# Epilogue x loads and output stores moved from the sync stream to the scalar stream

A Trainium2 kernel in raw Bass, reviewed for correctness before it was run.

## The reference

~~~python
import numpy as np
import jax
import jax.numpy as jnp
def _softmax(x, axis=-1):
    return jax.nn.softmax(x, axis=axis)
def _gelu(x):
    return jax.nn.gelu(x, approximate=True)
def _silu(x):
    return jax.nn.silu(x)
def _sigmoid(x):
    return jax.nn.sigmoid(x)
def _layernorm(x, axis=-1, eps=1e-05):
    m = jnp.mean(x, axis=axis, keepdims=True)
    v = jnp.var(x, axis=axis, keepdims=True)
    return (x - m) / jnp.sqrt(v + eps)
def _scatter_add(tgt, idx, src, axis=0):
    return tgt.at[idx].add(src)
def _segment_sum(src, seg, n):
    return jax.ops.segment_sum(src, seg, n)
kernel_name = 'mk_adj_resnorm_d1_adj_r2_fc2b85'
def setup_inputs(seed: int=0):
    np.random.seed(seed)
    _w = jnp.asarray
    def _rec_inputs():
        import jax
        import jax.numpy as jnp
        _gk = jax.random.key(seed)
        x = -0.000929 + 1 * jax.random.normal(jax.random.fold_in(_gk, 1), (8192, 128), jnp.float32)
        _a = jax.random.bernoulli(jax.random.fold_in(_gk, 2), 0.000488281, (8192, 8192))
        _a = jnp.logical_or(_a, jnp.eye(8192, dtype=bool))
        _af = _a.astype(jnp.float32)
        _af = _af * jax.random.uniform(jax.random.fold_in(_gk, 3), (8192, 8192), jnp.float32, 0.05, 1)
        adj = _af
        return (x, adj)
    x, adj = _rec_inputs()
    def _L0_gnn_setup():
        import jax, jax.numpy as jnp
        import numpy as np
        N, D = (4096, 128)
        key = jax.random.key(seed)
        k1, k2 = jax.random.split(key)
        h = jax.random.normal(k1, (N, D), dtype=jnp.float32)
        adj = jax.random.uniform(k2, (N, N), dtype=jnp.float32)
        I = jnp.eye(N, dtype=jnp.float32)
        lambda_ = jnp.array(1.0, dtype=jnp.float32)
        return {'h': h, 'adj': adj, 'I': I, 'lambda_': lambda_}
    _L0_gnn_all = _L0_gnn_setup()
    _L0_gnn_in = {k: v for k, v in _L0_gnn_all.items() if k in ('lambda_',)}
    del _L0_gnn_all
    return {'x': x, 'adj': adj, 'L0_gnn_lambda_': _L0_gnn_in['lambda_']}
def reference(x, adj, L0_gnn_lambda_):
    import jax
    import jax.numpy as jnp
    def _L0_gnn_ref(h, adj, I, lambda_):
        import jax, jax.numpy as jnp
        import numpy as np
        N, D = (4096, 128)
        lambda_max = 1.0 + jax.nn.relu(lambda_)
        alpha = (2.0 * lambda_max - 2.0) / lambda_max
        beta = 2.0 / lambda_max
        Ak = alpha * I + beta * adj
        row_sum = Ak.sum(axis=1)
        d_inv_sqrt = jnp.power(row_sum, -0.5)
        d_inv_sqrt = jnp.where(jnp.isinf(d_inv_sqrt), 0.0, d_inv_sqrt)
        A = d_inv_sqrt[:, None] * Ak * d_inv_sqrt[None, :]
        return A @ h
    eye = jnp.eye(8192, dtype=adj.dtype)
    x = _layernorm(x + _L0_gnn_ref(x, adj, eye, L0_gnn_lambda_), axis=-1)
    return x
_drawn_inputs = setup_inputs
def setup_inputs(seed=0):
    import zlib
    import numpy as np
    out = dict(_drawn_inputs(seed))
    spreads = {}
    factors = {}
    for name, (base, spread) in spreads.items():
        noise = np.random.default_rng([zlib.crc32(name.encode()), seed]).standard_normal(out[name].shape)
        drawn = base * np.exp(spread * noise) if base else spread * noise
        out[name] = jnp.asarray(drawn.astype(out[name].dtype))
    for name, factor in factors.items():
        out[name] = (out[name] * factor).astype(out[name].dtype)
    return out
~~~

## The kernel before

This version deadlocked:

~~~text
DeadlockException: Deadlock detected!
simulate(): machine quiescent with 32 timeline(s) still parked — deadlock:
  core 0 I-4496: parked on SemWait { wait: SyncWait { sync_type: semaphore, id: 108, ant_name: Some("gathered"), wait_mode: sem_ge_imm, wait_value: Some(245), wait_reg: None }, receive_overhead_ns: 12 }
  core 0 I-7033: parked on SemWait { wait: SyncWait { sync_type: semaphore, id: 125, ant_name: Some("own_scaled"), wait_mode: sem_ge_imm, wait_value: Some(1), wait_reg: None }, receive_overhead_ns: 7 }
  core 0 I-7035: parked on DeviceAcquire { device: Engine { engine: DVE, component: WAIT_STAGE }, role: OTHER, parts: DeviceParts { mask: 65535, mode: 0 } }
  core 0 I-7036: parked on DeviceAcquire { device: Engine { engine: DVE, component: WAIT_STAGE }, role: OTHER, parts: DeviceParts { mask: 65535, mode: 0 } }
  core 0 I-7037: parked on DeviceAcquire { device: Engine { engine: DVE, component: WAIT_STAGE }, role: OTHER, parts: DeviceParts { mask: 65535, mode: 0 } }
  core 0 I-7038: parked on DeviceAcquire { device: Engine { engine: DVE, component: WAIT_STAGE }, role: OTHER, parts: DeviceParts { mask: 65535, mode: 0 } }
  core 0 I-7040: parked on DeviceAcquire { device: Engine { engine: DVE, component: WAIT_STAGE }, role: OTHER, parts: DeviceParts { mask: 65535, mode: 0 } }
  core 0 I-7041: parked on DeviceAcquire { device: Engine { engine: DVE, component: WAIT_STAGE }, role: OTHER, parts: DeviceParts { mask: 65535, mode: 0 } }
[cut]
~~~

~~~python
from contextlib import ExitStack
import concourse.bass as bass
from concourse import mybir
ALU = mybir.AluOpType
ACT = mybir.ActivationFunctionType
AX = mybir.AxisListType
F32 = mybir.dt.float32
P = 128
K = 4
W = P * K
D = 128
EPS = 1e-5
BAND = 3
RING = 6
LANES = 4
BANKS = 4
TURN_LAG = 2
SUMS = 2
def gnn_resnorm(nc, x, adj, lam, out):
    N = x.shape[0]
    NP = N // W
    LAST = NP - 1
    adj_rows = adj.rearrange("c r p f -> (c r p) f")
    x_rows = x.rearrange("(r p k) d -> (r p) (k d)", p=P, k=K)
    out_rows = out.rearrange("(r p k) d -> (r p) (k d)", p=P, k=K)
    class Step:
        def __init__(self, t, before):
            self.t = t
            self.held = [t] + [r for r in range(t - BAND, t) if r >= 0] if t >= 0 else []
            self.pairs = max(0, LAST - (t + 1 + BAND))
            self.tail = LAST - t - self.pairs
            self.again = max(0, t - BAND)
            self.width = 2 if t >= 0 else 1
            if before is None:
                self.load0 = self.ring0 = self.prod0 = self.sum0 = 0
            else:
                self.load0, self.ring0, self.prod0, self.sum0 = before.ends
            w, cols = self.width, self.width - 1
            self.load_tail = self.load0 + w * self.pairs
            self.ring_tail = self.ring0 + w * self.pairs
            self.load_again = self.load_tail + w * self.tail
            self.ring_again = self.ring_tail + cols * self.tail
            self.prod_pairs = self.prod0 + len(self.held)
            self.prod_tail = self.prod_pairs + cols * self.pairs
            self.prod_again = self.prod_tail + cols * self.tail
            self.sum_tail = self.sum0 + w * self.pairs
            self.sum_end = self.sum_tail + w * self.tail
            self.ends = (self.load_again + self.again, self.ring_again + self.again,
                         self.prod_again + self.again, self.sum_end)
            self.after_row = min(2, self.again) if t < LAST else 0
    steps = []
    for t in range(-1, NP):
        steps.append(Step(t, steps[-1] if steps else None))
    final = steps[-1]
    def repeat(eng, count, unroll, body, first=0, apart=0):
        for s in range(first, first + apart):
            body(s, s, 0)
        first, count = first + apart, count - apart
        full = count // unroll
        if full >= 2:
            with eng.Fori(0, full) as i:
                for j in range(unroll):
                    body(i * unroll + (first + j), first + j, i)
        else:
            full = 0
        for s in range(first + full * unroll, first + count):
            body(s, s, 0)
    with ExitStack() as ctx:
        def sb(name, shape):
            return ctx.enter_context(nc.sbuf_tensor(name, shape, F32))
        def ps(name, shape):
            return ctx.enter_context(nc.psum_tensor(name, shape, F32))
        def sem(name):
            return ctx.enter_context(nc.semaphore(name))
        acc = sb("acc", [P, NP * W])
        part = sb("part", [P, NP * W])
        ring = sb("ring", [P, RING * K * W])
        held = sb("held", [P, (BAND + 1) * (BAND + 2) // 2 * K * W])
        block_sum = sb("block_sum", [P, SUMS * W])
        xin = sb("xin", [P, 2, W])
        y = sb("y", [P, 2, W])
        ones = sb("ones", [P, 1])
        neg_half = sb("neg_half", [P, K])
        ident = sb("ident", [P, P])
        lam_sb = sb("lam_sb", [P, 1])
        coef = sb("coef", [P, 8])
        alpha, beta = coef[:, 4:5], coef[:, 3:4]
        rs = sb("rs", [P, 5, K])
        d_all = sb("d_all", [P, NP * K])
        d_sq = sb("d_sq", [P, NP * K])
        own = sb("own", [P, NP * K])
        nbr = sb("nbr", [P, NP * K])
        stats = sb("stats", [P, 2, K, 6])
        mv = sb("mv", [P, 2, K, 2])
        rstd = sb("rstd", [P, 2, K])
        var_eps = sb("var_eps", [P, 2, K])
        shift = sb("shift", [P, 2, K])
        nmean = sb("nmean", [P, 2, K])
        prod = ps("prod", [P, BANKS * 512])
        row_ps = ps("row_ps", [P, 512])
        turned = ps("turned", [P, 2, 512])
        lane = [sem(f"load_lane{j}") for j in range(LANES)]
        ring_free = sem("ring_free")
        summed = sem("summed")
        part_added = sem("part_added")
        multiplied = sem("multiplied")
        gathered = sem("gathered")
        row_summed = sem("row_summed")
        pow_asked = sem("pow_asked")
        pow_done = sem("pow_done")
        y_ready = sem("y_ready")
        x_loaded = [sem(f"x_loaded{j}") for j in range(2)]
        lam_loaded = sem("lam_loaded")
        pool_set = sem("pool_set")
        ident_set = sem("ident_set")
        dve_chain = sem("dve_chain")
        pool_chain = sem("pool_chain")
        scales_ready = sem("scales_ready")
        xe_loaded = [sem(f"xe_loaded{j}") for j in range(2)]
        transposed = sem("transposed")
        nbr_scaled = sem("nbr_scaled")
        own_scaled = sem("own_scaled")
        stats_done = sem("stats_done")
        norm_ready = sem("norm_ready")
        normed = sem("normed")
        stored = [sem(f"stored{j}") for j in range(2)]
        def slot(q):
            return ring[:, bass.ds((q % RING) * (K * W), K * W)]
        def held_slot(r, c):
            d = c - r
            s = d * (d + 1) // 2 + c % (d + 1)
            return held[:, s * K * W:(s + 1) * K * W]
        def adj_block(c, r):
            return adj_rows[bass.ds((c * NP + r) * P, P), :]
        def bank(m):
            return prod[:, bass.ds((m % BANKS) * 512, 512)]
        def sum_buf(e):
            return block_sum[:, bass.ds((e % SUMS) * W, W)]
        def panel(t, r):
            return t[:, bass.ds(r * W, W)]
        def wait_load(eng, base, per, unroll, i, extra=0):
            value = base // LANES + 1 + extra + i * (per * unroll // LANES)
            if not isinstance(value, int) or value > 0:
                eng.wait_ge(lane[base % LANES], value * 16)
        def pair_unroll(w):
            return LANES // w
        def epilogue_rows():
            return final.held + list(range(final.again))
        def result(e):
            return out_buf[:, (e % 2) * W:(e % 2 + 1) * W]
        out_buf = held[:, 0:2 * W]
        mixed = held[:, 2 * W:4 * W]
        own_x = held[:, 4 * W:6 * W]
        def store(sp, e):
            r = epilogue_rows()[e]
            sp.wait_ge(normed, e + 1)
            sp.dma_start(out_rows[r * P:(r + 1) * P, :], result(e)).then_inc(stored[e % 2], 16)
        block = ctx.enter_context(nc.Block())
        @block.sync
        def _(sp):
            sp.dma_start(lam_sb[:, :], lam[0:1, 0:1].to_broadcast([P, 1])).then_inc(lam_loaded, 16)
            def load(dst, src, n, per, unroll, i):
                wait_load(sp, n, per, unroll, i, extra=-1)
                sp.dma_start(dst, src).then_inc(lane[n % LANES], 16)
            def load_ring(q, qbase, src, n, per, unroll, i):
                if qbase >= RING:
                    sp.wait_ge(ring_free, q - (RING - 1))
                load(slot(q), src, n, per, unroll, i)
            for st in steps:
                t, w = st.t, st.width
                u = pair_unroll(w)
                def pair(s, base, i):
                    n, q = st.load0 + w * base, st.ring0 + w * s
                    qb = st.ring0 + w * base
                    load_ring(q, qb, adj_block(LAST - s, t + 1), n, w, u, i)
                    if t >= 0:
                        load_ring(q + 1, qb + 1, adj_block(t, s + (t + 1)), n + 1, w, u, i)
                repeat(sp, st.pairs, u, pair, apart=RING if t < 0 else 0)
                for s in range(st.tail):
                    n, q = st.load_tail + w * s, st.ring_tail + s
                    c = LAST - st.pairs - s
                    if t >= 0 and s == 0:
                        sp.wait_ge(multiplied, st.prod_pairs)
                    load(held_slot(t + 1, c), adj_block(c, t + 1), n, 0, 0, 0)
                    if t >= 0:
                        load_ring(q, q, adj_block(t, t + 1 + st.pairs + s), n + 1, 0, 0, 0)
                def again(s, base, i):
                    load_ring(st.ring_again + s, st.ring_again + base, adj_block(t, s),
                              st.load_again + base, 1, LANES, i)
                repeat(sp, st.again, LANES, again)
            for e, r in enumerate(epilogue_rows()):
                if e >= 2:
                    sp.wait_ge(own_scaled, e - 1)
                else:
                    sp.wait_ge(y_ready, NP)
                sp.dma_start(xin[:, e % 2, :], x_rows[r * P:(r + 1) * P, :]).then_inc(xe_loaded[e % 2], 16)
                if e >= 2:
                    store(sp, e - 2)
            store(sp, NP - 2)
            store(sp, NP - 1)
            for j in range(2):
                sp.wait_ge(stored[j], 16 * (NP // 2))
        @block.tensor
        def _(pe):
            def product(rhs, m, mbase, t):
                if mbase >= BANKS:
                    pe.wait_ge(gathered, m - (BANKS - 1))
                for k in range(K):
                    mm = pe.matmul(bank(m), y[:, t % 2, k * D:(k + 1) * D], rhs[:, k * W:(k + 1) * W],
                                   start=(k == 0), stop=(k == K - 1))
                mm.then_inc(multiplied, 1)
            def row_sums(r, sums):
                pe.wait_ge(part_added, sums)
                for k in range(K):
                    mm = pe.matmul(row_ps[:, k:k + 1], part[:, r * W + k:(r + 1) * W:K], ones[:, :],
                                   start=True, stop=True)
                mm.then_inc(row_summed, 1)
            def turn(e):
                r = epilogue_rows()[e]
                pe.wait_ge(gathered, final.prod0 + e + 1)
                if e == 0:
                    pe.wait_ge(ident_set, 1)
                if e >= 2:
                    pe.wait_ge(nbr_scaled, e - 1)
                for k in range(K):
                    mm = pe.transpose(turned[:, e % 2, k * P:(k + 1) * P],
                                      acc[:, r * W + k:(r + 1) * W:K], ident[:, :])
                mm.then_inc(transposed, 1)
            pe.wait_ge(pool_set, 1)
            for st in steps:
                t, w = st.t, st.width
                u = pair_unroll(w)
                if t >= 0:
                    pe.wait_ge(y_ready, t + 1)
                    for j, r in enumerate(st.held):
                        product(held_slot(r, t), st.prod0 + j, st.prod0 + j, t)
                    def pair(s, base, i):
                        wait_load(pe, st.load0 + w * base + 1, w, u, i)
                        product(slot(st.ring0 + 1 + w * s), st.prod_pairs + s, st.prod_pairs + base, t)
                    repeat(pe, st.pairs, u, pair, apart=BANKS - 1 if t == 0 else 0)
                    for s in range(st.tail):
                        wait_load(pe, st.load_tail + w * s + 1, 0, 0, 0)
                        product(slot(st.ring_tail + s), st.prod_tail + s, st.prod_tail + s, t)
                if t == LAST:
                    break
                def again(s, base, i):
                    wait_load(pe, st.load_again + base, 1, LANES, i)
                    product(slot(st.ring_again + s), st.prod_again + s, st.prod_again + base, t)
                repeat(pe, st.again - st.after_row, LANES, again)
                row_sums(t + 1, st.sum_end)
                repeat(pe, st.after_row, LANES, again, first=st.again - st.after_row)
            for e in range(NP + TURN_LAG):
                if len(final.held) <= e < NP:
                    s = e - len(final.held)
                    wait_load(pe, final.load_again + s, 0, 0, 0)
                    product(slot(final.ring_again + s), final.prod0 + e, final.prod0 + e, LAST)
                if e >= len(final.held):
                    for f in range(e - TURN_LAG if e > len(final.held) else 0, e - TURN_LAG + 1):
                        turn(f)
        @block.vector
        def _(dve):
            link_count = [0]
            def link(ins):
                link_count[0] += 1
                ins.then_inc(dve_chain, 1)
                dve.wait_ge(dve_chain, link_count[0])
            link(nc.vector.memset(ones[:, :], 1.0))
            dve.wait_ge(lam_loaded, 16)
            link(nc.vector.tensor_scalar(coef[:, 0:1], lam_sb[:, :], 0.0, 1.0, ALU.max, ALU.add))
            link(nc.vector.reciprocal(coef[:, 1:2], coef[:, 0:1]))
            link(nc.vector.tensor_scalar(coef[:, 2:3], coef[:, 0:1], 2.0, -2.0, ALU.mult, ALU.add))
            link(nc.vector.tensor_scalar(beta, coef[:, 1:2], 2.0, None, ALU.mult))
            link(nc.vector.tensor_tensor(alpha, coef[:, 2:3], coef[:, 1:2], ALU.mult))
            dve.wait_ge(pool_set, 1)
            def block_sums(src, e, ebase, done=None):
                if ebase >= SUMS:
                    dve.wait_ge(part_added, e - (SUMS - 1))
                nc.vector.tensor_reduce(sum_buf(e), src.rearrange("p (k i) -> p i k", k=K), AX.X,
                                        ALU.add).then_inc(summed, 1)
            def free_slots(sums, count):
                dve.wait_ge(summed, sums)
                dve.sem_inc(ring_free, count)
            def gather(m, r):
                nc.vector.tensor_tensor(panel(acc, r), panel(acc, r), bank(m), ALU.add).then_inc(gathered, 1)
            def scale_x(r):
                dve.wait_ge(row_summed, r + 1)
                link(nc.vector.tensor_scalar(rs[:, 0, :], row_ps[:, 0:K], beta, alpha, ALU.mult, ALU.add))
                link(nc.vector.tensor_scalar(rs[:, 1, :], rs[:, 0, :], 0.0, None, ALU.is_equal))
                nc.vector.tensor_tensor(rs[:, 2, :], rs[:, 0, :], rs[:, 1, :], ALU.add).then_inc(pow_asked, 1)
                link(nc.vector.tensor_scalar(rs[:, 3, :], rs[:, 1, :], -1.0, 1.0, ALU.mult, ALU.add))
                dve.wait_ge(pow_done, r + 1)
                d = d_all[:, r * K:(r + 1) * K]
                link(nc.vector.tensor_tensor(d, rs[:, 4, :], rs[:, 3, :], ALU.mult))
                dve.wait_ge(x_loaded[r % 2], 16 * (r // 2 + 1))
                nc.vector.tensor_tensor(y[:, r % 2, :].rearrange("p (k d) -> p k d", k=K),
                                        xin[:, r % 2, :].rearrange("p (k d) -> p k d", k=K),
                                        d.unsqueeze(2).to_broadcast([P, K, D]), ALU.mult).then_inc(y_ready, 1)
            for st in steps[:-1]:
                t, w = st.t, st.width
                u = pair_unroll(w)
                for j, r in enumerate(st.held):
                    dve.wait_ge(multiplied, st.prod0 + j + 1)
                    gather(st.prod0 + j, r)
                def pair(s, base, i):
                    n, q, e = st.load0 + w * base, st.ring0 + w * s, st.sum0 + w * s
                    eb = st.sum0 + w * base
                    wait_load(dve, n, w, u, i)
                    block_sums(slot(q), e, eb)
                    if t >= 0:
                        wait_load(dve, n + 1, w, u, i)
                        block_sums(slot(q + 1), e + 1, eb + 1)
                        dve.wait_ge(multiplied, st.prod_pairs + s + 1)
                        free_slots(e + 2, 2)
                        gather(st.prod_pairs + s, s + (t + 1))
                    else:
                        free_slots(e + 1, 1)
                repeat(dve, st.pairs, u, pair, apart=SUMS if t < 0 else 0)
                for s in range(st.tail):
                    n, q, e = st.load_tail + w * s, st.ring_tail + s, st.sum_tail + w * s
                    c = LAST - st.pairs - s
                    wait_load(dve, n, 0, 0, 0)
                    block_sums(held_slot(t + 1, c), e, e)
                    if t >= 0:
                        wait_load(dve, n + 1, 0, 0, 0)
                        block_sums(slot(q), e + 1, e + 1)
                        dve.wait_ge(multiplied, st.prod_tail + s + 1)
                        free_slots(e + 2, 1)
                        gather(st.prod_tail + s, t + 1 + st.pairs + s)
                def again(s, base, i):
                    dve.wait_ge(multiplied, st.prod_again + s + 1)
                    dve.sem_inc(ring_free, 1)
                    gather(st.prod_again + s, s)
                repeat(dve, st.again - st.after_row, LANES, again)
                scale_x(t + 1)
                repeat(dve, st.after_row, LANES, again, first=st.again - st.after_row)
            dve.wait_ge(y_ready, NP)
            nc.vector.tensor_scalar(nbr[:, :], d_all[:, :], beta, None, ALU.mult)
            link(nc.vector.tensor_tensor(d_sq[:, :], d_all[:, :], d_all[:, :], ALU.mult))
            nc.vector.tensor_scalar(own[:, :], d_sq[:, :], alpha, 1.0, ALU.mult, ALU.add).then_inc(scales_ready, 1)
            def panel_stats(e):
                b = e % 2
                dve.wait_ge(nbr_scaled, e + 1)
                dve.wait_ge(own_scaled, e + 1)
                if e >= 2:
                    dve.wait_ge(norm_ready, e - 1)
                m = mixed[:, b * W:(b + 1) * W]
                link(nc.vector.tensor_tensor(m, m, own_x[:, b * W:(b + 1) * W], ALU.add))
                for k in range(K):
                    ins = nc.vector.bn_stats(stats[:, b, k, :], m[:, k * D:(k + 1) * D])
                link(ins)
                for k in range(K):
                    ins = nc.vector.bn_aggr(mv[:, b, k, :], stats[:, b, k, :])
                ins.then_inc(stats_done, 1)
            lag = TURN_LAG + 1
            for e in range(NP + lag):
                if e < NP:
                    dve.wait_ge(multiplied, final.prod0 + e + 1)
                    if e >= len(final.held):
                        dve.sem_inc(ring_free, 1)
                    gather(final.prod0 + e, epilogue_rows()[e])
                if e >= lag:
                    panel_stats(e - lag)
        @block.gpsimd
        def _(pool):
            link_count = [0]
            def link(ins):
                link_count[0] += 1
                ins.then_inc(pool_chain, 1)
                pool.wait_ge(pool_chain, link_count[0])
            nc.gpsimd.memset(part[:, :], 0.0)
            nc.gpsimd.memset(neg_half[:, :], -0.5)
            link(nc.gpsimd.memset(ident[:, :], 0.0))
            nc.gpsimd.affine_select(out=ident[:, :], in_=ident[:, :], compare_op=ALU.not_equal, fill=1.0,
                                    base=0, pattern=[[-1, P]], channel_multiplier=1).then_inc(ident_set, 1)
            nc.gpsimd.memset(acc[:, :], 0.0).then_inc(pool_set, 1)
            pool.wait_ge(pool_set, 1)
            def add_sums(e, ebase, r):
                pool.wait_ge(summed, e + 1)
                if ebase >= 1:
                    pool.wait_ge(part_added, e)
                nc.gpsimd.tensor_tensor(panel(part, r), panel(part, r), sum_buf(e),
                                        ALU.add).then_inc(part_added, 1)
            for st in steps[:-1]:
                t, w = st.t, st.width
                def pair(s, base, i):
                    e = st.sum0 + w * s
                    add_sums(e, st.sum0 + w * base, t + 1)
                    if t >= 0:
                        add_sums(e + 1, st.sum0 + w * base + 1, s + (t + 1))
                repeat(pool, st.pairs + st.tail, 2, pair, apart=1 if t < 0 else 0)
                pool.wait_ge(pow_asked, t + 2)
                nc.gpsimd.tensor_tensor(rs[:, 4, :], rs[:, 2, :], neg_half[:, :], ALU.pow).then_inc(pow_done, 1)
            def norm_scales(e):
                b = e % 2
                pool.wait_ge(stats_done, e + 1)
                if e >= 2:
                    pool.wait_ge(normed, e - 1)
                nc.gpsimd.tensor_scalar(nmean[:, b, :], mv[:, b, :, 0], -1.0, None, ALU.mult)
                link(nc.gpsimd.tensor_scalar(var_eps[:, b, :], mv[:, b, :, 1], EPS, None, ALU.add))
                link(nc.gpsimd.tensor_tensor(rstd[:, b, :], var_eps[:, b, :], neg_half[:, :], ALU.pow))
                nc.gpsimd.tensor_tensor(shift[:, b, :], nmean[:, b, :], rstd[:, b, :],
                                        ALU.mult).then_inc(norm_ready, 1)
            pool.wait_ge(scales_ready, 1)
            pool.wait_ge(multiplied, final.prod_pairs)
            for e in range(NP + 1):
                if e < NP:
                    r, b = epilogue_rows()[e], e % 2
                    pool.wait_ge(xe_loaded[b], 16 * (e // 2 + 1))
                    if e >= 2:
                        pool.wait_ge(stats_done, e - 1)
                    nc.gpsimd.tensor_tensor(
                        own_x[:, b * W:(b + 1) * W].rearrange("p (k d) -> p k d", k=K),
                        xin[:, b, :].rearrange("p (k d) -> p k d", k=K),
                        own[:, r * K:(r + 1) * K].unsqueeze(2).to_broadcast([P, K, D]),
                        ALU.mult).then_inc(own_scaled, 1)
                if e >= 1:
                    norm_scales(e - 1)
        @block.scalar
        def _(act):
            for r in range(NP):
                if r >= 2:
                    act.wait_ge(y_ready, r - 1)
                act.dma_start(xin[:, r % 2, :], x_rows[r * P:(r + 1) * P, :]).then_inc(x_loaded[r % 2], 16)
            act.wait_ge(scales_ready, 1)
            act.wait_ge(multiplied, final.prod_pairs)
            for e in range(NP + 2):
                if e < NP:
                    r, b = epilogue_rows()[e], e % 2
                    act.wait_ge(transposed, e + 1)
                    for k in range(K):
                        ins = nc.scalar.activation(mixed[:, b * W + k * D:b * W + (k + 1) * D],
                                                   turned[:, b, k * P:(k + 1) * P], ACT.Copy,
                                                   scale=nbr[:, r * K + k:r * K + k + 1])
                    ins.then_inc(nbr_scaled, 1)
                if e >= 2:
                    f, b = e - 2, e % 2
                    act.wait_ge(norm_ready, f + 1)
                    if f >= 2:
                        act.wait_ge(stored[b], 16 * (f // 2))
                    for k in range(K):
                        ins = nc.scalar.activation(result(f)[:, k * D:(k + 1) * D],
                                                   mixed[:, b * W + k * D:b * W + (k + 1) * D], ACT.Identity,
                                                   bias=shift[:, b, k:k + 1], scale=rstd[:, b, k:k + 1])
                    ins.then_inc(normed, 1)
def kernel(x, adj, L0_gnn_lambda_):
    import numpy as np
    import concourse.bacc as bacc
    from concourse.bass_utils import run_bass_kernel_spmd
    x, adj, lam = np.asarray(x), np.asarray(adj), np.asarray(L0_gnn_lambda_)
    NP = x.shape[0] // W
    blocks = adj.reshape(NP, W, NP, P, K).transpose(2, 0, 3, 4, 1).reshape(NP, NP, P, K * W)
    arrays = {"x_dram": np.ascontiguousarray(x), "adj_dram": np.ascontiguousarray(blocks),
              "lam_dram": np.ascontiguousarray(lam.reshape(1, 1))}
    nc = bacc.Bacc("TRN2", target_bir_lowering=False, num_devices=1)
    args = [nc.dram_tensor(n, a.shape, mybir.dt.from_np(a.dtype), kind="ExternalInput").ap()
            for n, a in arrays.items()]
    out = nc.dram_tensor("out_dram", x.shape, F32, kind="ExternalOutput").ap()
    gnn_resnorm(nc, *args, out)
    r = run_bass_kernel_spmd(nc, [arrays], core_ids=[0])
    return r.results[0]["out_dram"]
~~~

## The change

The previous version stopped because the sync engine could reach the epilogue's x loads only after the last ring loads. Those loads needed slots that the vector engine frees behind work depending on the same x panels. The change leaves the sync stream with the `lam_sb` load and the adjacency loads only. The scalar engine now prefetches each epilogue x panel one iteration ahead, stores each normalised panel right after producing it, and waits for the last stores.

~~~diff
--- before.py
+++ after.py
@@ -150,12 +150,8 @@
             return out_buf[:, (e % 2) * W:(e % 2 + 1) * W]
         out_buf = held[:, 0:2 * W]
         mixed = held[:, 2 * W:4 * W]
         own_x = held[:, 4 * W:6 * W]
-        def store(sp, e):
-            r = epilogue_rows()[e]
-            sp.wait_ge(normed, e + 1)
-            sp.dma_start(out_rows[r * P:(r + 1) * P, :], result(e)).then_inc(stored[e % 2], 16)
         block = ctx.enter_context(nc.Block())
         @block.sync
         def _(sp):
             sp.dma_start(lam_sb[:, :], lam[0:1, 0:1].to_broadcast([P, 1])).then_inc(lam_loaded, 16)
@@ -187,20 +183,8 @@
                 def again(s, base, i):
                     load_ring(st.ring_again + s, st.ring_again + base, adj_block(t, s),
                               st.load_again + base, 1, LANES, i)
                 repeat(sp, st.again, LANES, again)
-            for e, r in enumerate(epilogue_rows()):
-                if e >= 2:
-                    sp.wait_ge(own_scaled, e - 1)
-                else:
-                    sp.wait_ge(y_ready, NP)
-                sp.dma_start(xin[:, e % 2, :], x_rows[r * P:(r + 1) * P, :]).then_inc(xe_loaded[e % 2], 16)
-                if e >= 2:
-                    store(sp, e - 2)
-            store(sp, NP - 2)
-            store(sp, NP - 1)
-            for j in range(2):
-                sp.wait_ge(stored[j], 16 * (NP // 2))
         @block.tensor
         def _(pe):
             def product(rhs, m, mbase, t):
                 if mbase >= BANKS:
@@ -420,11 +404,19 @@
             for r in range(NP):
                 if r >= 2:
                     act.wait_ge(y_ready, r - 1)
                 act.dma_start(xin[:, r % 2, :], x_rows[r * P:(r + 1) * P, :]).then_inc(x_loaded[r % 2], 16)
+            def load_x(e):
+                r = epilogue_rows()[e]
+                if e >= 2:
+                    act.wait_ge(own_scaled, e - 1)
+                act.dma_start(xin[:, e % 2, :], x_rows[r * P:(r + 1) * P, :]).then_inc(xe_loaded[e % 2], 16)
             act.wait_ge(scales_ready, 1)
+            load_x(0)
             act.wait_ge(multiplied, final.prod_pairs)
             for e in range(NP + 2):
+                if e + 1 < NP:
+                    load_x(e + 1)
                 if e < NP:
                     r, b = epilogue_rows()[e], e % 2
                     act.wait_ge(transposed, e + 1)
                     for k in range(K):
@@ -441,8 +433,13 @@
                         ins = nc.scalar.activation(result(f)[:, k * D:(k + 1) * D],
                                                    mixed[:, b * W + k * D:b * W + (k + 1) * D], ACT.Identity,
                                                    bias=shift[:, b, k:k + 1], scale=rstd[:, b, k:k + 1])
                     ins.then_inc(normed, 1)
+                    r = epilogue_rows()[f]
+                    act.wait_ge(normed, f + 1)
+                    act.dma_start(out_rows[r * P:(r + 1) * P, :], result(f)).then_inc(stored[b], 16)
+            for j in range(2):
+                act.wait_ge(stored[j], 16 * (NP // 2))
 def kernel(x, adj, L0_gnn_lambda_):
     import numpy as np
     import concourse.bacc as bacc
     from concourse.bass_utils import run_bass_kernel_spmd
~~~

## The check

The check is the build for the chip, then a run in the instruction-level simulator with its race detector on. The run must end, and the outputs must be finite and agree with the reference within bounds. The ways it can end:

A. it passes
B. a data race: two accesses to the same memory (SBUF, PSUM or DRAM) that nothing orders, a PSUM bank conflict among them
C. a semaphore race: a wait that different increments can meet, or an increment or clear that is not ordered with a wait and can change what the wait sees
D. deadlock or hang: instructions wait on each other for ever, whether the build finds the cycle, the simulator stops, or the run times out
E. NaN or inf turns up in an output or on the way
F. wrong values: finite, but they differ from the reference by more than the check allows
G. a read of memory that was never written or still holds another tile's data, or an access out of bounds
H. the build refuses the kernel: no space, an operand or instruction that the hardware rules do not allow, or a check of the builder such as low-precision accumulation
I. the chip stops the program with an error

## The review, before the run

Sizes: N = 8192, so NP = 16 and LAST = 15. The final step has `held` = [15, 12, 13, 14], `again` = 12, `final.prod0` = 240 and `final.prod_pairs` = 244. The epilogue runs 16 panels over two-deep buffers.

**Old cycle.** DVE stopped in `panel_stats(0)` on `own_scaled`, while SP sat in ring loads ahead of the x loads. `load_x(0)` now follows `scales_ready`, so Pool can raise `own_scaled` without SP. This cycle is gone.

**New cycles.**
- ACT trip e calls `load_x(e + 1)`, which waits for `own_scaled` >= e. Pool raises that in its trip e-1, which needs at most `stats_done` >= e-1 (from `norm_scales(e-2)`).
- DVE trip e runs `panel_stats(e-3)`, which needs ACT trip e-3. That trip needs turn(e-3), issued in PE trip e-1 (turns 0 to 2 in trip 4), and it needs gather e-3.
- ACT's `norm_ready` >= f+1 comes after its own `nbr_scaled` increment for e = f+2.
- No cycle found.

**xin.** The first epilogue loads follow `scales_ready`, which DVE raises after `dve.wait_ge(y_ready, NP)`, so the old readers are finished. Later loads wait for the `own_scaled` of panel e-2. Safe.

**DMA semaphores.** `xe_loaded[b]` and `stored[b]` each have one transfer in flight. Panel f waits for `stored[b]` >= 16*(f//2), and the end waits for 128, which is 8 stores of 16. Safe.

**Output.** ACT waits for `normed` >= f+1 before its DMA, and reuse of `result(f)` waits for `stored`. Safe.

**turned, prod.** `turn(e)` waits for `nbr_scaled` >= e-1, and the two halves are separate banks. `product` waits for `gathered` >= m-3 over four banks. Safe.

**held aliases.** `out_buf` and `mixed` lie in held slot 0, and `own_x` lies in slot 1. The last product from slot 0 is m = 240. ACT and Pool both wait for `multiplied` >= 244. Safe.

**own_x, stats, mv, rstd, shift.** `stats_done` >= e-1, `norm_ready` >= e-1 and `normed` >= e-1 guard reuse. Safe.

**mixed: the least trusted place.** It has two buffers, `mixed = held[:, 2 * W:4 * W]`, and three users per panel:
1. ACT writes the scaled transpose and raises `nbr_scaled`.
2. DVE adds `own_x` in place and reads the sum in `bn_stats`.
3. ACT reads it again for `result(f)` with f = e-2.

In ACT's trip e the write for panel e comes before the read for panel e-2, and both use b = e % 2. At e = 2 ACT writes `mixed[0]` after two waits:
- `own_scaled` >= 2 (inside `load_x(3)`) comes from Pool's trip 1, before `norm_scales(0)`. It implies no `stats_done`.
- `transposed` >= 3 comes from `turn(2)`, which needs `gathered` >= 243 and `nbr_scaled` >= 1. Neither is behind `panel_stats(0)`.

DVE's add and `bn_stats` on `mixed[0]` for panel 0 start once `nbr_scaled` >= 1. Nothing orders them against ACT's panel 2 write. No wait on `stats_done` exists in the scalar stream.

The same holds at e = 3. By then ACT has seen only `norm_ready` >= 1 and `own_scaled` >= 3, which imply `panel_stats(0)` but not `panel_stats(1)`.

In the other direction, DVE's in-place add for panel 2 is unordered with ACT's read of `mixed[0]` for f = 0. DVE needs only `nbr_scaled` >= 3, `own_scaled` >= 3 and `norm_ready` >= 1, and none of these follows `normed` 1.

Even with lucky timing the values would be wrong. `result(0)` would normalise panel 2's data with panel 0's `rstd` and `shift`. Panels f = 0 to 13 are affected; only f = 14 and 15 have no later write.

The earlier run could not expose this, because DVE parked before touching `mixed`. A repair needs the normalise block of trip e ahead of its scaling block, or a third buffer with a wait on the earlier reader.

**Numerics and layout.** The stride-4 transposes restore the `(r p k) d` order. `bn_aggr` gives mean and variance per 128-wide row, and eps precedes the power. Fine. The changed calls use operand forms that already built.

The detector should report unordered accesses to `mixed` before any output comparison.

A 2%, B 86%, C 2%, D 3%, E 0.5%, F 5%, G 0.5%, H 0.5%, I 0.5%

Forecast: B

## The result

The version failed with a data race.

~~~text
RaceCondition: Single-core race (core 0)
WRITE(held) without proper synchronization with prior op WRITE(held) which is DVE instruction #606, but this WRITE is only synchronized with DVE instructions through #604.
Prior Instruction I-6967 : DVE TensorTensor wait:S[own_scaled]>=1 out=[dt.float32@held_set+1024:[[20480, 128], [1, 512]]] in=[dt.float32@held_set+1024:[[20480, 128], [1, 512]], dt.float32@held_set+2048:[[20480, 128], [1, 512]]] op=AluOpType.add  update:S[dve_chain]++1
Current Instruction I-8247 : ACT Activation wait:S[transposed]>=3 out=[dt.float32@held_set+1024:[[20480, 128], [1, 128]]] in=[dt.float32@turned_set:[[1024, 128], [1, 128]], 0, dt.float32@nbr_set+52:[[64, 128], [1, 1]], 0] func=ActivationFunctionType.Copy 
~~~

## The repair

A later version passed the same check. Against the failing version:

~~~diff
--- before.py
+++ after.py
@@ -15,6 +15,7 @@
 LANES = 4
 BANKS = 4
 TURN_LAG = 2
+MIXED = 4
 SUMS = 2
 def gnn_resnorm(nc, x, adj, lam, out):
     N = x.shape[0]
@@ -149,8 +150,8 @@
         def result(e):
             return out_buf[:, (e % 2) * W:(e % 2 + 1) * W]
         out_buf = held[:, 0:2 * W]
-        mixed = held[:, 2 * W:4 * W]
-        own_x = held[:, 4 * W:6 * W]
+        own_x = held[:, 2 * W:4 * W]
+        mixed = held[:, 4 * W:(4 + MIXED) * W]
         block = ctx.enter_context(nc.Block())
         @block.sync
         def _(sp):
@@ -327,7 +328,7 @@
                 dve.wait_ge(own_scaled, e + 1)
                 if e >= 2:
                     dve.wait_ge(norm_ready, e - 1)
-                m = mixed[:, b * W:(b + 1) * W]
+                m = mixed[:, e % MIXED * W:(e % MIXED + 1) * W]
                 link(nc.vector.tensor_tensor(m, m, own_x[:, b * W:(b + 1) * W], ALU.add))
                 for k in range(K):
                     ins = nc.vector.bn_stats(stats[:, b, k, :], m[:, k * D:(k + 1) * D])
@@ -419,19 +420,23 @@
                 if e < NP:
                     r, b = epilogue_rows()[e], e % 2
                     act.wait_ge(transposed, e + 1)
+                    m0 = e % MIXED * W
+                    if e >= MIXED:
+                        act.wait_ge(stats_done, e - MIXED + 1)
                     for k in range(K):
-                        ins = nc.scalar.activation(mixed[:, b * W + k * D:b * W + (k + 1) * D],
+                        ins = nc.scalar.activation(mixed[:, m0 + k * D:m0 + (k + 1) * D],
                                                    turned[:, b, k * P:(k + 1) * P], ACT.Copy,
                                                    scale=nbr[:, r * K + k:r * K + k + 1])
                     ins.then_inc(nbr_scaled, 1)
                 if e >= 2:
                     f, b = e - 2, e % 2
+                    m0 = f % MIXED * W
                     act.wait_ge(norm_ready, f + 1)
                     if f >= 2:
                         act.wait_ge(stored[b], 16 * (f // 2))
                     for k in range(K):
                         ins = nc.scalar.activation(result(f)[:, k * D:(k + 1) * D],
-                                                   mixed[:, b * W + k * D:b * W + (k + 1) * D], ACT.Identity,
+                                                   mixed[:, m0 + k * D:m0 + (k + 1) * D], ACT.Identity,
                                                    bias=shift[:, b, k:k + 1], scale=rstd[:, b, k:k + 1])
                     ins.then_inc(normed, 1)
                     r = epilogue_rows()[f]
~~~

## Which parts matter

Each of these was run through the same check:

- only the part of the repair at lines 18 to 18 (from `SUMS = 2`) of the failing version: failed with a data race, as before
- the repair without its part at lines 152 to 153 (from `mixed = held[:, 2 * W:4 * W]`) of the failing version: was refused by the build ("IndexError: slice (Some(1024), Some(1536), None) for dimension 1 is out of range [0, 1024] for [128, 1024] /   line 460, in kernel: gnn_resnorm(nc, *args, out) /   line 245, in gnn_resnorm: @block.vector")
- the repair without its part at lines 330 to 330 (from `m = mixed[:, b * W:(b + 1) * W]`) of the failing version: failed with a data race ("RaceCondition: Single-core race (core 0) / WRITE(held) without proper synchronization with prior op READ(held) which is Activation instruction #33, but this WRITE is only synchronized with Activation instructions through #32. / Prior Instruction I-8252 : ACT Activation wait:S[norm_ready]>=1 out=[dt.float32@held_set:[[20480, 128], [1, 128]]] in=[dt.float32@held_set+2048:[[20480, 128], [1, 128]], dt.float32@shift_set:[[8, 128], [1, 1]], dt.float32@rstd_set:[[8, 128], [1, 1]], 0] func=ActivationFunctionType.Identity ")
- the repair without its part at lines 422 to 423 (from `for k in range(K):`) of the failing version: failed with a data race, as before
- the repair without its part at lines 429 to 429 (from `act.wait_ge(norm_ready, f + 1)`) of the failing version: failed with a data race ("RaceCondition: Single-core race (core 0) / READ(held) without proper synchronization with prior op WRITE(held) which is Activation instruction #29, but this READ is only synchronized with Activation instructions through #22. / Prior Instruction I-8247 : ACT Activation wait:S[transposed]>=3 out=[dt.float32@held_set+3072:[[20480, 128], [1, 128]]] in=[dt.float32@turned_set:[[1024, 128], [1, 128]], 0, dt.float32@nbr_set+52:[[64, 128], [1, 1]], 0] func=ActivationFunctionType.Copy ")
- the repair without its part at lines 434 to 434 (from `mixed[:, b * W + k * D:b * W + (k + 1) * D], ACT.Identity,`) of the failing version: failed with a data race ("RaceCondition: Single-core race (core 0) / READ(held) without proper synchronization with prior op WRITE(held) which is Activation instruction #49, but this READ is only synchronized with Activation instructions through #46. / Prior Instruction I-8276 : ACT Activation wait:S[stats_done]>=1 out=[dt.float32@held_set+2048:[[20480, 128], [1, 128]]] in=[dt.float32@turned_set:[[1024, 128], [1, 128]], 0, dt.float32@nbr_set:[[64, 128], [1, 1]], 0] func=ActivationFunctionType.Copy ")

## Why

**The fault.** `mixed = held[:, 2 * W:4 * W]` has two buffers, but the scalar stream needs a panel to survive longer than that. In trip e the scalar engine writes panel e into `mixed[:, b * W + k * D:...]`. It then reads panel f = e - 2 from the same expression, with `f, b = e - 2, e % 2`. Both use one buffer, and the write comes first in code. Before that write nothing in the stream waits for the vector engine's work on panel e - 2.

**The message.** The current instruction, I-8247, waits for `transposed` >= 3, so e = 2. Its scale at `nbr_set+52` agrees: `epilogue_rows()[2]` is 13, and 13 * 4 = 52. Its output at `held_set+1024` is 2 * W, the start of `mixed`.

The prior instruction, I-6967, waits for `own_scaled` >= 1. It is the in-place add of `panel_stats(0)` on the same address.

`turn(2)` waits for `gathered` >= 240 + 2 + 1 = 243, so through that wait it knows of the vector engine's work up to the gather m = 242; its other wait, `nbr_scaled` >= 1, is raised by the scalar engine's trip 0 and adds nothing later. In vector trip 3 the gather m = 243 comes next, and then the add. Counting back from the add, #606, with waits uncounted, gives #605 for m = 243 and #604 for m = 242. This is the tool's "only synchronized with DVE instructions through #604". The other waits of the scalar engine by then, `own_scaled` >= 2 among them, imply no `stats_done`.

The diff did not write these lines. The earlier version had the same order and stopped in a deadlock first.

**The repair.** Four buffers, indexed `e % MIXED` by every user, remove the fault. Panel f is written in trip f, read in trip f + 2 and overwritten in trip f + 4.

By trip f + 2 the scalar engine has waited for `norm_ready` >= f + 1, which Pool raises only after `stats_done` >= f + 1. It has also waited for its own `normed` >= f + 1 before the store. The vector add of panel f + 4 follows `nbr_scaled`, which is raised after that. So this is a cure, and it also corrects which panel is normalised.

**The partial runs.** The three users must agree on the address. Scalar instructions count as 16 x loads, then `load_x(0)` as #17. Trip 2 then writes in #29 to #32 and reads in #33 to #36.

- The constant alone changes nothing.
- Without the wider `mixed`, the vector slice 1024 to 1536 runs past 1024.
- Without line 330, the vector add still uses two buffers and collides with #33, the read for f = 0. The colliding write is not printed. Panel 2 is the first whose two indices differ.
- Without the part at 422 to 423, the scalar write stays on two buffers and the race returns as before.
- Without the part at 429, `m0` keeps the write's value. The scalar engine reads #29's output at `held_set+3072`, panel 2, with no wait that covers that write.
- Without line 434, the read for f = 2 in trip 4 hits `mixed[0]`, which #49 has just overwritten with panel 4. Trip 2's store is #37, trip 3 takes #38 to #47, and `load_x(5)` is #48.

**Not settled.** The run without 422 to 423 also drops the index change, so it does not test the wait on `stats_done` by itself. By the code that wait is already implied through `norm_ready` in trip e - 2. Three buffers should suffice by the same reasoning (not run). Swapping the places of `own_x` and `mixed` looks like layout only (not run separately). The output values of the failing version were never compared.

## On a chip

It would do harm: the scalar stream overwrites panel e - 2 before it reads that panel, so the wrong panel is normalised, and the vector engine's add and statistics can meet half-replaced data. This rests on the code's order and on the Trainium skill's page "Trainium Architecture — The Big Picture", which says that engines run independently and synchronise only through semaphores; no chip run is shown.

## The review in hindsight

The review was right, and the report names the pair it predicted: the scalar write of panel 2 against the vector add of panel 0. The deciding step was "the write for panel e comes before the read for panel e-2, and both use b = e % 2", followed by tracing each wait ahead of that write. It found that `own_scaled` >= 2 comes before `norm_scales(0)`, and that `transposed` >= 3 rests on `gathered` >= 243 and `nbr_scaled` >= 1, neither behind `panel_stats(0)`. The first of these is the bound at which the tool's #604 stands.

The opposite direction it described, the vector add of panel 2 against the scalar read for f = 0, fits the report of the run without line 330, which prints that read but not the instruction that writes.

One small gap remains. It treated the scalar engine's read after its own write only as a wrong value. That read also has no wait on the write, a kind of access the tool refused in the runs without 429 and without 434.

## What to carry to other kernels

When a software pipeline works on panel e and panel e - L in one trip, count the trips from a buffer's write to its last read and compare that with the number of buffers. If the write of panel e comes before the read of panel e - L, L buffers are too few. For each reuse, find the wait that implies the last access, read or in-place write, on every engine, and follow it through the semaphores. When a deadlock is cleared, review the code behind the old stopping point as if it were new, since the deadlocked run did not get past that point.
